# Setup work spread through the first trip, and the last residual sum moved to the vector engine, in a three-stage pipelined ViT tower kernel

A Trainium2 kernel in raw Bass, reviewed for correctness before it was run.

## The reference

~~~python
import numpy as np
import jax
import jax.numpy as jnp
def _softmax(x, axis=-1):
    return jax.nn.softmax(x, axis=axis)
def _gelu(x):
    return jax.nn.gelu(x, approximate=True)
def _silu(x):
    return jax.nn.silu(x)
def _sigmoid(x):
    return jax.nn.sigmoid(x)
def _layernorm(x, axis=-1, eps=1e-05):
    m = jnp.mean(x, axis=axis, keepdims=True)
    v = jnp.var(x, axis=axis, keepdims=True)
    return (x - m) / jnp.sqrt(v + eps)
def _scatter_add(tgt, idx, src, axis=0):
    return tgt.at[idx].add(src)
def _segment_sum(src, seg, n):
    return jax.ops.segment_sum(src, seg, n)
kernel_name = 'mk_vit_tower_cls_d1_tok_img1024_r4_055836'
def setup_inputs(seed: int=0):
    np.random.seed(seed)
    _w = jnp.asarray
    def _rec_inputs():
        import jax
        import jax.numpy as jnp
        _rk = jax.random.key(seed)
        x = -0.00016672 + 0.999947 * jax.random.normal(jax.random.fold_in(_rk, 1), (32, 3, 96, 96), jnp.float32)
        cls_tok = 0.02 * jax.random.normal(jax.random.fold_in(_rk, 5), (1, 1, 256), jnp.float32)
        return (x, cls_tok)
    x, cls_tok = _rec_inputs()
    def _L0_tok_setup():
        import jax, jax.numpy as jnp
        import numpy as np
        DIM = 256
        IMG = 96
        P = 16
        C = 3
        TEMP = 10000.0
        EPS = 1e-05
        PATCH_DIM = C * P * P
        HP = IMG // P
        def layernorm(x, gamma, beta):
            mu = jnp.mean(x, axis=-1, keepdims=True)
            var = jnp.var(x, axis=-1, keepdims=True)
            return (x - mu) * jax.lax.rsqrt(var + EPS) * gamma + beta
        def posemb_sincos_2d(h, w, dim, dtype):
            y, x = jnp.meshgrid(jnp.arange(h), jnp.arange(w), indexing='ij')
            omega = jnp.arange(dim // 4, dtype=jnp.float32) / (dim // 4 - 1)
            omega = 1.0 / TEMP ** omega
            y = y.reshape(-1)[:, None] * omega[None, :]
            x = x.reshape(-1)[:, None] * omega[None, :]
            pe = jnp.concatenate((jnp.sin(x), jnp.cos(x), jnp.sin(y), jnp.cos(y)), axis=1)
            return pe.astype(dtype)
        key = jax.random.key(seed)
        ks = jax.random.split(key, 8)
        B = 64
        img = jax.random.normal(ks[0], (B, C, IMG, IMG), dtype=jnp.float32)
        cls_token = jax.random.normal(ks[1], (1, 1, DIM), dtype=jnp.float32)
        cls_pos_embedding = jax.random.normal(ks[2], (1, 1, DIM), dtype=jnp.float32)
        ln1_g = jnp.ones((PATCH_DIM,), jnp.float32)
        ln1_b = jnp.zeros((PATCH_DIM,), jnp.float32)
        W = jax.random.normal(ks[3], (PATCH_DIM, DIM), dtype=jnp.float32) / np.sqrt(PATCH_DIM)
        bias = jnp.zeros((DIM,), jnp.float32)
        ln2_g = jnp.ones((DIM,), jnp.float32)
        ln2_b = jnp.zeros((DIM,), jnp.float32)
        return {'img': img, 'cls_token': cls_token, 'cls_pos_embedding': cls_pos_embedding, 'ln1_g': ln1_g, 'ln1_b': ln1_b, 'W': W, 'bias': bias, 'ln2_g': ln2_g, 'ln2_b': ln2_b}
    _L0_tok_all = _L0_tok_setup()
    _L0_tok_in = {k: v for k, v in _L0_tok_all.items() if k in ('cls_token', 'cls_pos_embedding', 'ln1_g', 'ln1_b', 'W', 'bias', 'ln2_g', 'ln2_b')}
    del _L0_tok_all
    def _L0_attn_setup():
        import jax, jax.numpy as jnp
        import numpy as np
        B, S, DM, H = (4, 256, 256, 16)
        D = DM // H
        def _split_heads(x):
            return x.reshape(x.shape[0], x.shape[1], H, D).transpose(0, 2, 1, 3)
        key = jax.random.key(seed)
        ks = jax.random.split(key, 16)
        sc = 0.02
        return {'hidden_states': jax.random.normal(ks[0], (B, S, DM), jnp.float32), 'wq': jax.random.normal(ks[1], (DM, DM), jnp.float32) * sc, 'bq': jax.random.normal(ks[2], (DM,), jnp.float32) * sc, 'wk': jax.random.normal(ks[3], (DM, DM), jnp.float32) * sc, 'bk': jax.random.normal(ks[4], (DM,), jnp.float32) * sc, 'wv': jax.random.normal(ks[5], (DM, DM), jnp.float32) * sc, 'bv': jax.random.normal(ks[6], (DM,), jnp.float32) * sc, 'wo': jax.random.normal(ks[7], (DM, DM), jnp.float32) * sc, 'bo': jax.random.normal(ks[8], (DM,), jnp.float32) * sc, 'wfq': jax.random.normal(ks[9], (DM, DM), jnp.float32) * sc, 'bfq': jax.random.normal(ks[10], (DM,), jnp.float32) * sc, 'wfg': jax.random.normal(ks[11], (DM, DM), jnp.float32) * sc, 'bfg': jax.random.normal(ks[12], (DM,), jnp.float32) * sc, 'up': jax.random.normal(ks[13], (H, 1, D), jnp.float32) * sc, 'uz': jax.random.normal(ks[14], (H, 1, D), jnp.float32) * sc}
    _L0_attn_all = _L0_attn_setup()
    _L0_attn_in = {k: v for k, v in _L0_attn_all.items() if k in ('wq', 'bq', 'wk', 'bk', 'wv', 'bv', 'wo', 'bo', 'wfq', 'bfq', 'wfg', 'bfg', 'up', 'uz')}
    del _L0_attn_all
    def _L0_ffn_setup():
        import jax, jax.numpy as jnp
        import numpy as np
        B, S, D, E, H, O = (4, 512, 256, 8, 512, 256)
        key = jax.random.key(seed)
        ks = jax.random.split(key, 8)
        sd = 1.0 / np.sqrt(D)
        sh = 1.0 / np.sqrt(H)
        return {'x': jax.random.normal(ks[0], (B, S, D), dtype=jnp.float32), 'gate_w': jax.random.uniform(ks[1], (D, E), jnp.float32, -sd, sd), 'gate_b': jax.random.uniform(ks[2], (E,), jnp.float32, -sd, sd), 'expert_w': jax.random.uniform(ks[3], (E, D, H), jnp.float32, -sd, sd), 'expert_b': jax.random.uniform(ks[4], (E, H), jnp.float32, -sd, sd), 'out_w': jax.random.uniform(ks[5], (H, O), jnp.float32, -sh, sh), 'out_b': jax.random.uniform(ks[6], (O,), jnp.float32, -sh, sh)}
    _L0_ffn_all = _L0_ffn_setup()
    _L0_ffn_in = {k: v for k, v in _L0_ffn_all.items() if k in ('gate_w', 'gate_b', 'expert_w', 'expert_b', 'out_w', 'out_b')}
    del _L0_ffn_all
    return {'x': x, 'cls_tok': cls_tok, 'L0_tok_cls_token': _L0_tok_in['cls_token'], 'L0_tok_cls_pos_embedding': _L0_tok_in['cls_pos_embedding'], 'L0_tok_ln1_g': _L0_tok_in['ln1_g'], 'L0_tok_ln1_b': _L0_tok_in['ln1_b'], 'L0_tok_W': _L0_tok_in['W'], 'L0_tok_bias': _L0_tok_in['bias'], 'L0_tok_ln2_g': _L0_tok_in['ln2_g'], 'L0_tok_ln2_b': _L0_tok_in['ln2_b'], 'L0_attn_wq': _L0_attn_in['wq'], 'L0_attn_bq': _L0_attn_in['bq'], 'L0_attn_wk': _L0_attn_in['wk'], 'L0_attn_bk': _L0_attn_in['bk'], 'L0_attn_wv': _L0_attn_in['wv'], 'L0_attn_bv': _L0_attn_in['bv'], 'L0_attn_wo': _L0_attn_in['wo'], 'L0_attn_bo': _L0_attn_in['bo'], 'L0_attn_wfq': _L0_attn_in['wfq'], 'L0_attn_bfq': _L0_attn_in['bfq'], 'L0_attn_wfg': _L0_attn_in['wfg'], 'L0_attn_bfg': _L0_attn_in['bfg'], 'L0_attn_up': _L0_attn_in['up'], 'L0_attn_uz': _L0_attn_in['uz'], 'L0_ffn_gate_w': _L0_ffn_in['gate_w'], 'L0_ffn_gate_b': _L0_ffn_in['gate_b'], 'L0_ffn_expert_w': _L0_ffn_in['expert_w'], 'L0_ffn_expert_b': _L0_ffn_in['expert_b'], 'L0_ffn_out_w': _L0_ffn_in['out_w'], 'L0_ffn_out_b': _L0_ffn_in['out_b']}
def reference(x, cls_tok, L0_tok_cls_token, L0_tok_cls_pos_embedding, L0_tok_ln1_g, L0_tok_ln1_b, L0_tok_W, L0_tok_bias, L0_tok_ln2_g, L0_tok_ln2_b, L0_attn_wq, L0_attn_bq, L0_attn_wk, L0_attn_bk, L0_attn_wv, L0_attn_bv, L0_attn_wo, L0_attn_bo, L0_attn_wfq, L0_attn_bfq, L0_attn_wfg, L0_attn_bfg, L0_attn_up, L0_attn_uz, L0_ffn_gate_w, L0_ffn_gate_b, L0_ffn_expert_w, L0_ffn_expert_b, L0_ffn_out_w, L0_ffn_out_b):
    import jax
    import jax.numpy as jnp
    def _L0_tok_ref(img, cls_token, cls_pos_embedding, ln1_g, ln1_b, W, bias, ln2_g, ln2_b):
        import jax, jax.numpy as jnp
        import numpy as np
        DIM = 256
        IMG = 96
        P = 16
        C = 3
        TEMP = 10000.0
        EPS = 1e-05
        PATCH_DIM = C * P * P
        HP = IMG // P
        def layernorm(x, gamma, beta):
            mu = jnp.mean(x, axis=-1, keepdims=True)
            var = jnp.var(x, axis=-1, keepdims=True)
            return (x - mu) * jax.lax.rsqrt(var + EPS) * gamma + beta
        def posemb_sincos_2d(h, w, dim, dtype):
            y, x = jnp.meshgrid(jnp.arange(h), jnp.arange(w), indexing='ij')
            omega = jnp.arange(dim // 4, dtype=jnp.float32) / (dim // 4 - 1)
            omega = 1.0 / TEMP ** omega
            y = y.reshape(-1)[:, None] * omega[None, :]
            x = x.reshape(-1)[:, None] * omega[None, :]
            pe = jnp.concatenate((jnp.sin(x), jnp.cos(x), jnp.sin(y), jnp.cos(y)), axis=1)
            return pe.astype(dtype)
        b = img.shape[0]
        x = img.reshape(b, C, HP, P, HP, P)
        x = jnp.transpose(x, (0, 2, 4, 3, 5, 1))
        x = x.reshape(b, HP, HP, PATCH_DIM)
        x = layernorm(x, ln1_g, ln1_b)
        x = jnp.einsum('bhwp,pd->bhwd', x, W) + bias
        x = layernorm(x, ln2_g, ln2_b)
        pe = posemb_sincos_2d(HP, HP, DIM, x.dtype)
        x = x.reshape(b, HP * HP, DIM) + pe[None]
        cls_tokens = jnp.broadcast_to(cls_token + cls_pos_embedding, (b, 1, DIM))
        return jnp.concatenate((cls_tokens, x), axis=1)
    def _L0_attn_ref(hidden_states, wq, bq, wk, bk, wv, bv, wo, bo, wfq, bfq, wfg, bfg, up, uz):
        import jax, jax.numpy as jnp
        import numpy as np
        B, S, DM, H = (4, 256, 256, 16)
        D = DM // H
        def _split_heads(x):
            return x.reshape(x.shape[0], x.shape[1], H, D).transpose(0, 2, 1, 3)
        key_len = hidden_states.shape[1]
        mixed_q = hidden_states @ wq + bq
        mixed_k = hidden_states @ wk + bk
        mixed_v = hidden_states @ wv + bv
        glo = jnp.mean(mixed_q, axis=1, keepdims=True)
        c = jnp.tanh(mixed_q @ wfq + bfq + (glo @ wfg + bfg))
        c = _split_heads(c)
        p = jnp.sum(c * up[None], axis=-1)
        z = jnp.sum(c * uz[None], axis=-1)
        P = jax.nn.sigmoid(p) * key_len
        Z = jax.nn.sigmoid(z) * key_len
        j = jnp.arange(key_len, dtype=P.dtype)
        G = -(j[None, None, None, :] - P[..., None]) ** 2 * 2.0 / Z[..., None] ** 2
        q = _split_heads(mixed_q)
        k = _split_heads(mixed_k)
        v = _split_heads(mixed_v)
        scores = jnp.einsum('bhqd,bhkd->bhqk', q, k) / jnp.sqrt(jnp.float32(D))
        scores = scores + G
        probs = jax.nn.softmax(scores, axis=-1)
        ctx = jnp.einsum('bhqk,bhkd->bhqd', probs, v)
        ctx = ctx.transpose(0, 2, 1, 3).reshape(ctx.shape[0], key_len, H * D)
        return ctx @ wo + bo
    def _L0_ffn_ref(x, gate_w, gate_b, expert_w, expert_b, out_w, out_b):
        import jax, jax.numpy as jnp
        import numpy as np
        B, S, D, E, H, O = (4, 512, 256, 8, 512, 256)
        Bq, Sq, Dq = x.shape
        xt = x.reshape(-1, Dq)
        logits = xt @ gate_w + gate_b
        idx = jnp.argmax(logits, axis=-1)
        all_out = jnp.einsum('td,edh->teh', xt, expert_w) + expert_b[None]
        onehot = jax.nn.one_hot(idx, expert_w.shape[0], dtype=x.dtype)
        sel = jnp.einsum('te,teh->th', onehot, all_out)
        out = sel @ out_w + out_b
        return out.reshape(Bq, Sq, -1)
    h = _L0_tok_ref(x, L0_tok_cls_token, L0_tok_cls_pos_embedding, L0_tok_ln1_g, L0_tok_ln1_b, L0_tok_W, L0_tok_bias, L0_tok_ln2_g, L0_tok_ln2_b)
    h = jnp.concatenate([jnp.broadcast_to(cls_tok, (h.shape[0], 1, h.shape[2])), h], axis=1)
    h = h + _L0_attn_ref(_layernorm(h, axis=-1), L0_attn_wq, L0_attn_bq, L0_attn_wk, L0_attn_bk, L0_attn_wv, L0_attn_bv, L0_attn_wo, L0_attn_bo, L0_attn_wfq, L0_attn_bfq, L0_attn_wfg, L0_attn_bfg, L0_attn_up, L0_attn_uz)
    h = h + _L0_ffn_ref(_layernorm(h, axis=-1), L0_ffn_gate_w, L0_ffn_gate_b, L0_ffn_expert_w, L0_ffn_expert_b, L0_ffn_out_w, L0_ffn_out_b)
    return h
_drawn_inputs = setup_inputs
def setup_inputs(seed=0):
    import zlib
    import numpy as np
    out = dict(_drawn_inputs(seed))
    spreads = {'L0_tok_ln1_g': (1.0, 0.2),
     'L0_tok_ln1_b': (0.0, 0.1),
     'L0_tok_bias': (0.0, 0.1),
     'L0_tok_ln2_g': (1.0, 0.2),
     'L0_tok_ln2_b': (0.0, 0.1)}
    factors = {'cls_tok': 2.68,
     'L0_attn_wq': 7.269,
     'L0_attn_bq': 8.0,
     'L0_attn_wk': 4.309,
     'L0_attn_bk': 200.0,
     'L0_attn_wfq': 8.0,
     'L0_attn_bfq': 59.738,
     'L0_attn_wfg': 8.0,
     'L0_attn_bfg': 108.588,
     'L0_attn_up': 8.0,
     'L0_attn_uz': 8.0,
     'L0_ffn_expert_b': 3.456,
     'L0_ffn_out_b': 2.788}
    for name, (base, spread) in spreads.items():
        noise = np.random.default_rng([zlib.crc32(name.encode()), seed]).standard_normal(out[name].shape)
        drawn = base * np.exp(spread * noise) if base else spread * noise
        out[name] = jnp.asarray(drawn.astype(out[name].dtype))
    for name, factor in factors.items():
        out[name] = (out[name] * factor).astype(out[name].dtype)
    return out
~~~

## The kernel before

This version passed the check below.

Parts that the change does not touch are left out, as marked.

~~~python
import numpy as np
import concourse.bass as bass
from concourse import mybir
from concourse.alu_op_type import AluOpType as ALU
from contextlib import ExitStack
F32 = mybir.dt.float32
F32R = mybir.dt.float32r
U32 = mybir.dt.uint32
ACT = mybir.ActivationFunctionType
AX = mybir.AxisListType
BATCH, CH, IMG, PATCH = 32, 3, 96, 16
GRID = IMG // PATCH
DIM = 256
PDIM = CH * PATCH * PATCH
KC = DIM // 128
PC = PDIM // 128
SEQ = GRID * GRID + 2
HEADS, HD = 16, 16
HH = HEADS // 2
EXPERTS, HID = 8, 512
HC = HID // 128
IMGS = 3
TOK = IMGS * SEQ
TILES = -(-BATCH // IMGS)
EPS = 1e-5
PAIR = 2 * SEQ
HALF = HH * SEQ
ROOT2 = float(np.sqrt(2.0))
C_ID, C_PE, C_MASK, C_IOTA, C_SEL = 0, 128, 384, 385, 393
C_END = C_SEL + TOK
L_G1, L_B1, L_BQ, L_BK, L_BFQ, L_BFG, L_BV = 0, 6, 12, 14, 16, 18, 20
L_UPZ, L_GATE, L_EB = 22, 86, 102
L_END = L_EB + HC * EXPERTS
R_BIAS, R_G2, R_BO, R_OB, R_GB = 0, 256, 512, 768, 1024
R_END = 1032
def vit_tower(nc, x, w_patch, w_attn, w_exp, w_out, consts, j_values, cols, rows, heads4, out):
    es = ExitStack()
    with es:
        def sb(name, shape, dt=F32):
            return es.enter_context(nc.sbuf_tensor(name, shape, dt))
        def sem(name):
            return es.enter_context(nc.semaphore(name))
# ... lines 43 to 52 left out
        WQ, WK, WV, WFQ, WO, WFG = range(6)
# ... lines 54 to 66 left out
        bias1 = sb("bias1", [TOK, DIM])
        extra = sb("extra", [TOK, DIM])
        bias_o = sb("bias_o", [TOK, DIM])
        nhalf = sb("nhalf", [TOK, 1])
# ... lines 71 to 142 left out
        hotT = sb("hotT", [EXPERTS, TOK], F32R)
        acc = sb("acc", [TOK, 2, DIM])
        biases = wp[:].rearrange("p k d -> p (k d)")[0:TOK, 2 * HEADS * SEQ:2 * HEADS * SEQ + DIM]
        res = sb("res", [TOK, DIM])
        fold_bias = res[0:EXPERTS]
        bank = [es.enter_context(nc.psum_tensor(f"bank{i}", [128, 512], F32)) for i in range(8)]
        ident = cst[:, C_ID:C_ID + 128]
        idtok = cst[0:TOK, C_ID:C_ID + TOK]
        pe_pos = cst[0:TOK, C_PE:C_PE + DIM]
        patch_mask = cst[0:TOK, C_MASK:C_MASK + 1]
        iota8 = cst[0:TOK, C_IOTA:C_IOTA + EXPERTS]
# ... lines 154 to 157 left out
        done = {name: sem("s_" + name) for name in """ld_cst ld_col ld_row ld_head4 ld_wp ld_wa ld_wout ld_j
            zeros nhalf bias_cols wp_hi wp_lo wa_hi wa_lo wb_lo gate_hi gate_lo jmat
            mm_bias1 mm_bias_o mm_extra mm_fb bias1 bias_o extra gamma2 fold_bias fbias_hi fbias_lo
            wexp_hi wexp_lo wout_hi wout_lo mm_fold fold_hi fold_lo table
            ld_x st1 mv1 ve1 rs1 xn mm_xT xT_hi xT_lo mm_y y st2 mv2 ve2 rs2 yg h h_res
            st3 mv3 ve3 rs3 hn mm_hT hT_hi hT_lo mm_qk qt kt q q_hi q_lo q_bd mm_k k k_hi k_lo k_bd
            mm_v v_s v_bd gsum glo_hi glo_lo mm_c craw mm_cT cth mm_pz epz epz1 rp sps spn sp_hi sp_lo mm_spT spT
            mm_g mm_s sq sc smax sd ex ssum rsum pr mm_pT pT mm_ctx ctx_hi ctx_lo mm_o h2
            st4 mv4 ve4 rs4 un mm_uT uT_hi uT_lo mm_lg logit top topi topf hot mm_f acc
            mm_hotT hotT mm_fbias biases res stored""".split()}
        ld_wexp = [sem(f"s_ld_wexp{n}") for n in range(EXPERTS // 2)]
        block = es.enter_context(nc.Block())
        def free(eng, semaphore, n):
            if not (isinstance(n, int) and n <= 0):
                eng.wait_ge(semaphore, n)
        def flat(t):
# ... lines 174 to 181 left out
        def wait_apart(eng, semaphore, n, settled):
            if not isinstance(n, int):
                eng.wait_ge(settled, 1)
            eng.wait_ge(semaphore, n)
# ... lines 186 to 189 left out
        def has_next(i):
            return not (isinstance(i, int) and i >= TILES - 1)
        def pair_weights(n):
            if n % 2 == 0:
                return wexp[:]
            return wa[:].rearrange("p w k d -> p (w k d)")[:, 0:2 * HC * DIM].rearrange("p (e j d) -> p e j d", e=2, j=HC)
        def fold_at(i, place):
            if not isinstance(i, int):
                return ()
            return {(0, "projected"): (0,), (0, "patches"): (1,), (0, "end"): (2,), (1, "patch product"): (3,),
                    (1, "tokens"): (4,), (1, "projected"): (5,), (1, "patches"): (6,), (1, "end"): (7,)}.get((i, place), ())
        def split_at(i, place):
            if not isinstance(i, int):
                return ()
            return {(0, "projected"): (2,), (0, "patches"): (3,), (0, "end"): (4,), (1, "patch product"): (5,),
                    (1, "tokens"): (6,),
                    (1, "context"): (7,)}.get((i, place), ())
        def run(eng, iteration):
            iteration(0, True, False, False)
            iteration(1, True, True, False)
            iteration(2, True, True, True)
            with eng.Fori(3, TILES - 2) as i:
                iteration(i, True, True, True)
            iteration(TILES - 2, True, True, True)
            iteration(TILES - 1, True, True, True)
            iteration(TILES, False, True, True)
            iteration(TILES + 1, False, False, True)
        @block.sync
        def _(sync):
# ... lines 219 to 232 left out
            def iteration(i, a, b, c):
                if a:
                    if isinstance(i, int) and i == 0:
                        sync.wait_ge(done["zeros"], 3)
                    sync.wait_ge(done["k_lo"], i + 1)
                    for hd in range(HH):
                        part = slice(hd * HD, (hd + 1) * HD)
                        sync.dma_start(
                            k_bd[part, :, hd, :].bitcast(F32),
                            k_s[part].rearrange("p a k t -> p (a k) t").bitcast(F32)).then_inc(done["k_bd"], 16)
                    if not (isinstance(i, int) and i >= TILES - 2):
                        patches = x[bass.ds((i + 2) * TOK, TOK), :]
                        sync.wait_ge(done["xn"], i + 2)
# ... lines 246 to 248 left out
                    for g in range(IMGS):
                        for par in range(2):
                            sync.dma_start(v_bd[par * SEQ:(par + 1) * SEQ, g, :],
                                           v_s[g * SEQ:(g + 1) * SEQ, par].rearrange("p a b d -> p (a b d)"))\
                                .then_inc(done["v_bd"], 16)
                if isinstance(i, int) and i == 0:
                    load_experts(3)
                if c:
                    sync.wait_ge(done["res"], i - 1)
                    sync.dma_start(out[bass.ds((i - 2) * TOK, TOK), :], res[:]).then_inc(done["stored"], 16)
            run(sync, iteration)
            sync.wait_ge(done["stored"], 16 * TILES)
        @block.gpsimd
        def _(pool):
# ... lines 263 to 272 left out
            def iteration(i, a, b, c):
                if a:
                    rstd(rs2[:], ve2[:], done["ve2"], done["rs2"], i + 1)
                    rstd(rs3[:], ve3[:], done["ve3"], done["rs3"], i + 1)
                if isinstance(i, int) and i == 0:
                    pool.wait_ge(done["mm_bias_o"], 1)
                    for j in (WFQ, WO, WFG):
# ... lines 280 to 283 left out
                    for n in range(2):
                        pool.wait_ge(done["smax"], 2 * (i - 1) + n + 1)
                        pool.tensor_tensor(half(sd, n), half(sc, n), to_keys(smax, n), ALU.subtract)\
                            .then_inc(done["sd"], 1)
                    for n in range(2):
                        pool.wait_ge(done["rsum"], 2 * (i - 1) + n + 1)
                        if n == 0:
                            free(pool, done["mm_pT"], 2 * (i - 1))
                        pool.tensor_tensor(half(pr, n), half(ex, n), to_keys(rsum, n), ALU.mult)\
                            .then_inc(done["pr"], 1)
                if a:
                    pool.wait_ge(done["q_hi"], i + 1)
                    pool.tensor_tensor(q_lo[:], q[:], q_hi[:].bitcast(F32), ALU.subtract).then_inc(done["q_lo"], 1)
                    if has_next(i):
                        rstd(rs1[:], ve1[:], done["ve1"], done["rs1"], i + 2)
                if b:
                    rstd(rs4[:], ve4[:], done["ve4"], done["rs4"], i)
                if a:
                    if isinstance(i, int) and i == 0:
                        pool.wait_ge(done["bias_o"], 1)
                    pool.wait_ge(done["h"], i + 1)
                    free(pool, done["h2"], i)
                    pool.tensor_tensor(h_res[:], h[:], bias_o[:], ALU.add).then_inc(done["h_res"], 1)
                if c:
                    pool.wait_ge(done["acc"], EXPERTS * (i - 1))
                    free(pool, done["stored"], 16 * (i - 2))
                    pool.tensor_tensor(res[:], acc[:, 0, :], acc[:, 1, :], ALU.add).then_inc(done["res"], 1)
            run(pool, iteration)
        @block.scalar
        def _(act):
            act.dma_start(col[:], cols).then_inc(done["ld_col"], 16)
            act.dma_start(row[:], rows.to_broadcast([TOK, R_END])).then_inc(done["ld_row"], 16)
            act.dma_start(head4[:], heads4).then_inc(done["ld_head4"], 16)
            act.dma_start(sd[0:4 * HEADS].rearrange("p h t -> p (h t)"), j_values).then_inc(done["ld_j"], 16)
            act.dma_start(wout[:], w_out).then_inc(done["ld_wout"], 16)
            act.wait_ge(done["nhalf"], 1)
            act.activation(epz[:, 0:1], nhalf[:], ACT.Exp).then_inc(done["table"], 1)
            act.wait_ge(done["ld_col"], 16)
            act.wait_ge(done["ld_wp"], 16)
            for j in range(PC):
                act.activation(wp_hi[:, j, :], wp[:, j, :], ACT.Copy,
                               scale=col[:, L_G1 + j:L_G1 + j + 1]).then_inc(done["wp_hi"], 1)
            def attention_weights():
                act.wait_ge(done["ld_wa"], 16)
                for j in range(6):
                    act.copy(wa_hi[:, j], wa[:, j]).then_inc(done["wa_hi"], 1)
            def rest_of_weights():
# ... lines 331 to 357 left out
            def iteration(i, a, b, c):
                first = isinstance(i, int) and i == 0
                def exponentials():
                    for n in range(2):
# ... lines 362 to 365 left out
                def probabilities(n):
# ... lines 367 to 369 left out
                    act.copy(flat(pT[:, n * HH // 2:(n + 1) * HH // 2, :]), bank[6 + n][0:PAIR, 0:HH // 2 * TOK])\
                        .then_inc(done["pT"], 1)
                if first:
                    patches_hi(0, 0)
                    patches_hi(1, 0)
                    attention_weights()
                if b:
                    act.wait_ge(done["mm_spT"], i)
# ... lines 378 to 382 left out
                if b:
                    for n in range(2):
# ... lines 385 to 387 left out
                        act.activation(flat(sq[:, n * HH:(n + 1) * HH, :]), bank[6 + n][0:TOK, 0:HALF], ACT.Square)\
                            .then_inc(done["sq"], 1)
                if isinstance(i, int) and i < 2:
                    fold(i, "patch product")
                if a:
                    act.wait_ge(done["mm_hT"], i + 1)
                    free(act, done["mm_v"], i)
                    act.copy(flat(hT_hi[:]), bank[0][:, 0:KC * TOK]).then_inc(done["hT_hi"], 1)
                if first:
                    rest_of_weights()
                if b:
# ... lines 399 to 415 left out
                if a:
                    if first:
                        act.wait_ge(done["bias_cols"], 2)
                        act.wait_ge(done["zeros"], 3)
# ... lines 420 to 441 left out
                if c:
                    act.wait_ge(done["mm_fbias"], i - 1)
                    free(act, done["res"], i - 2)
                    act.copy(biases, bank[5][0:TOK, 0:DIM]).then_inc(done["biases"], 1)
                fold(i, "projected")
# ... lines 447 to 457 left out
                if a:
# ... lines 459 to 464 left out
                    act.activation(epz[:], bank[4][0:TOK, DIM:DIM + 2 * HEADS], ACT.Exp, scale=-1.0).then_inc(done["epz"], 1)
                    if first:
                        act.wait_ge(done["zeros"], 3)
                    for part, t in enumerate((q_hi, q_lo)):
                        for j in range(KC):
                            ins = act.copy(diag(q_bd, KC * part + j), images(t.bitcast(F32), j))
                    ins.then_inc(done["q_bd"], 1)
                fold(i, "end")
            run(act, iteration)
        @block.tensor
        def _(pe):
            def mm3(o, left, right):
                last = len(left) - 1
                for n, ((lh, ll), (rh, rl)) in enumerate(zip(left, right)):
                    pe.matmul(o, lh, rh, start=(n == 0), stop=False)
                    pe.matmul(o, lh, rl, start=False, stop=False)
                    ins = pe.matmul(o, ll, rh, start=False, stop=(n == last))
                return ins
            def fixed_terms():
                pe.wait_ge(done["ld_col"], 16)
                pe.wait_ge(done["ld_wp"], 16)
                for j in range(PC):
                    ins = pe.matmul(bank[4][0:TOK, 0:DIM], col[:, L_B1 + j:L_B1 + j + 1].to_broadcast([128, TOK]),
                                    wp[:, j, :], start=(j == 0), stop=(j == PC - 1))
                ins.then_inc(done["mm_bias1"], 1)
                pe.wait_ge(done["ld_head4"], 16)
                pe.matmul(bank[3][0:TOK, 0:DIM], sel4, head4[:], start=True, stop=True).then_inc(done["mm_extra"], 1)
            def biases_through():
                pe.wait_ge(done["ld_wa"], 16)
                for j in range(KC):
                    ins = pe.matmul(bank[5][0:TOK, 0:DIM], col[:, L_BV + j:L_BV + j + 1].to_broadcast([128, TOK]),
                                    wa[:, WO, j, :], start=(j == 0), stop=(j == KC - 1))
                ins.then_inc(done["mm_bias_o"], 1)
                pe.wait_ge(done["ld_wout"], 16)
                for j in range(HC):
                    ins = pe.matmul(bank[7][0:EXPERTS, 0:DIM], ebT[:, j, :], wout[:, j, :],
                                    start=(j == 0), stop=(j == HC - 1))
                ins.then_inc(done["mm_fb"], 1)
            def fold(i, place):
                for e in fold_at(i, place):
                    if e == 0:
                        pe.wait_ge(done["wout_lo"], 1)
                    pe.wait_ge(done["wexp_lo"], e + 1)
                    if e >= 2:
                        pe.wait_ge(done["fold_lo"], e - 1)
                    for m in range(KC):
                        part = slice(m * 128, (m + 1) * 128)
                        ins = mm3(bank[2 + e % 2][:, m * DIM:(m + 1) * DIM],
                                  [(wexp_hi[:, e % 2, j, part], wexp_lo[:, e % 2, j, part]) for j in range(HC)],
                                  [(wout_hi[:, j, :], wout_lo[:, j, :]) for j in range(HC)])
                    ins.then_inc(done["mm_fold"], 1)
# ... lines 516 to 521 left out
            def iteration(i, a, b, c):
                first = isinstance(i, int) and i == 0
                hT = [(hT_hi[:, j, :], hT_lo[:, j, :]) for j in range(KC)]
                uT = [(uT_hi[:, j, :], uT_lo[:, j, :]) for j in range(KC)]
# ... lines 526 to 530 left out
                def experts(*which):
                    for e in which:
# ... lines 533 to 535 left out
                        if e % 2:
                            ins.then_inc(done["mm_f"], 1)
                if first:
                    pe.wait_ge(done["ld_cst"], 16)
                    transpose_patches(0, 0)
# ... lines 541 to 543 left out
                if a:
                    pe.wait_ge(done["xT_lo"], 2 * (i + 1))
                    mm3(bank[0][0:TOK, 0:DIM], [(xT_hi[:, j, :], xT_lo[:, j, :]) for j in range(PC)],
                        [(wp_hi[:, j, :], wp_lo[:, j, :]) for j in range(PC)]).then_inc(done["mm_y"], 1)
                if first:
                    biases_through()
                if b:
                    if isinstance(i, int) and i == 1:
                        pe.wait_ge(done["extra"], 1)
                        pe.wait_ge(done["fold_bias"], 1)
                        pe.wait_ge(done["jmat"], 1)
# ... lines 555 to 574 left out
                if c:
                    pe.wait_ge(done["uT_lo"], i - 1)
                    pe.wait_ge(done["sq"], 2 * i if b else 2 * TILES)
                    if isinstance(i, int) and i == 2:
                        pe.wait_ge(done["fold_lo"], EXPERTS)
                    mm3(bank[7][0:TOK, DIM:DIM + EXPERTS], uT,
                        [(gate_hi[:, j, :], gate_lo[:, j, :]) for j in range(KC)]).then_inc(done["mm_lg"], 1)
                    experts(0, 1)
                    free(pe, done["acc"], EXPERTS * (i - 2))
                    experts(2)
                fold(i, "patch product")
# ... lines 586 to 591 left out
                if a:
                    if first:
                        pe.wait_ge(done["wa_lo"], 2)
                    pe.wait_ge(done["hT_lo"], i + 1)
                    mm3(bank[1][0:TOK, 0:2 * DIM].rearrange("p (w d) -> p w d", w=2), hT,
                        [(wa_hi[:, WQ:WK + 1, j, :], wa_lo[:, WQ:WK + 1, j, :]) for j in range(KC)])\
                        .then_inc(done["mm_qk"], 1)
                if a:
                    if first:
                        pe.wait_ge(done["wa_lo"], 3)
                    mm3(bank[0][0:TOK, 0:DIM], hT, [(wa_hi[:, WV, j, :], wa_lo[:, WV, j, :]) for j in range(KC)])\
# ... lines 603 to 610 left out
                if c:
                    pe.wait_ge(done["acc"], EXPERTS * (i - 2) + 2)
                    experts(4)
                fold(i, "projected")
# ... lines 615 to 628 left out
                if a:
                    pe.wait_ge(done["v_s"], i + 1)
                    pe.wait_ge(done["q_lo"], i + 1)
                    pe.wait_ge(done["glo_lo"], i + 1)
                    if first:
                        pe.wait_ge(done["wb_lo"], 3)
                    mm3(bank[0][0:TOK, 0:DIM], [(q_hi[:, j, :], q_lo[:, j, :]) for j in range(KC)] +
# ... lines 636 to 658 left out
                if c:
                    pe.wait_ge(done["acc"], EXPERTS * (i - 2) + 4)
                    experts(6)
                if b:
# ... lines 663 to 678 left out
        def _(dve):
            def stats(in_ap, st, s_st, mv, s_mv, ve, s_ve, n, between=None):
# ... lines 681 to 685 left out
                dve.wait_ge(s_mv, n)
                dve.tensor_scalar(ve[:], mv[:, 1:2], EPS, None, ALU.add).then_inc(s_ve, 1)
            def normalise(o, in_ap, mv, rs, s_rs, n, result):
                dve.wait_ge(s_rs, n)
                dve.tensor_scalar(o, in_ap, mv[:, 0:1], rs[:], ALU.subtract, ALU.mult).then_inc(result, 1)
            def ln1(n, between=None):
# ... lines 692 to 696 left out
                    between()
                wait_apart(dve, done["st1"], n, done["ve1"])
                dve.bn_aggr(mv1[:], st1[:].rearrange("p a b -> p (a b)")).then_inc(done["mv1"], 1)
                dve.wait_ge(done["mv1"], n)
                dve.tensor_scalar(ve1[:], mv1[:, 1:2], EPS, None, ALU.add).then_inc(done["ve1"], 1)
            ln1(1)
            dve.wait_ge(done["ld_col"], 16)
            dve.tensor_scalar(bk4[:], col[:, L_BK:L_BK + KC], 0.25, None, ALU.mult).then_inc(done["bias_cols"], 1)
            dve.tensor_tensor(bf[:], col[:, L_BFQ:L_BFQ + KC], col[:, L_BFG:L_BFG + KC], ALU.add)\
                .then_inc(done["bias_cols"], 1)
            normalise(xn[:], xt[:], mv1, rs1, done["rs1"], 1, done["xn"])
            dve.wait_ge(done["ld_wp"], 16)
            for j in range(PC):
                dve.wait_ge(done["wp_hi"], j + 1)
                dve.scalar_tensor_tensor(wp_lo[:, j, :], wp[:, j, :], col[:, L_G1 + j:L_G1 + j + 1],
                                         wp_hi[:, j, :].bitcast(F32), ALU.mult, ALU.subtract).then_inc(done["wp_lo"], 1)
            def fixed_terms():
                dve.wait_ge(done["ld_row"], 16)
                dve.wait_ge(done["ld_cst"], 16)
                dve.tensor_scalar(gamma2[:], row[:, R_G2:R_G2 + DIM], patch_mask, None, ALU.mult).then_inc(done["gamma2"], 1)
                dve.wait_ge(done["mm_bias1"], 1)
                dve.tensor_tensor(bias1[:], bank[4][0:TOK, 0:DIM], row[:, R_BIAS:R_BIAS + DIM], ALU.add)\
                    .then_inc(done["bias1"], 1)
                dve.wait_ge(done["mm_extra"], 1)
                dve.tensor_tensor(extra[:], bank[3][0:TOK, 0:DIM], pe_pos, ALU.add).then_inc(done["extra"], 1)
            def attention_weights(*which):
                for j in which:
                    dve.wait_ge(done["wa_hi"], j + 1)
                    dve.tensor_tensor(wa_lo[:, j], wa[:, j], wa_hi[:, j].bitcast(F32), ALU.subtract)\
                        .then_inc(done["wa_lo"], 1)
            def weights_of_stage_c():
                dve.wait_ge(done["mm_bias_o"], 1)
                dve.tensor_tensor(bias_o[:], bank[5][0:TOK, 0:DIM], row[:, R_BO:R_BO + DIM], ALU.add)\
                    .then_inc(done["bias_o"], 1)
                dve.wait_ge(done["mm_fb"], 1)
                dve.tensor_tensor(fold_bias, bank[7][0:EXPERTS, 0:DIM], row[0:EXPERTS, R_OB:R_OB + DIM], ALU.add)\
                    .then_inc(done["fold_bias"], 1)
                dve.wait_ge(done["wout_hi"], 1)
                dve.tensor_tensor(wout_lo[:], wout[:], wout_hi[:].bitcast(F32), ALU.subtract).then_inc(done["wout_lo"], 1)
                expert_lo(0)
                expert_lo(1)
                dve.wait_ge(done["fold_bias"], 1)
                dve.tensor_copy(fbias_hi[:], fold_bias).then_inc(done["fbias_hi"], 1)
                dve.wait_ge(done["fbias_hi"], 1)
                dve.tensor_tensor(fbias_lo[:], fold_bias, fbias_hi[:].bitcast(F32), ALU.subtract)\
                    .then_inc(done["fbias_lo"], 1)
                dve.tensor_tensor(gate_lo[:], gate, gate_hi[:].bitcast(F32), ALU.subtract).then_inc(done["gate_lo"], 1)
            def expert_lo(e):
                dve.wait_ge(done["wexp_hi"], e + 1)
                if e >= 2:
                    dve.wait_ge(done["mm_fold"], e - 1)
                dve.tensor_tensor(wexp_lo[:, e % 2], pair_weights(e // 2)[:, e % 2],
                                  wexp_hi[:, e % 2].bitcast(F32), ALU.subtract).then_inc(done["wexp_lo"], 1)
            def fold(i, place):
                for e in fold_at(i, place):
                    dve.wait_ge(done["fold_hi"], e + 1)
                    o, hi = (t[:, e].rearrange("p k d -> p (k d)") for t in (fold_lo, fold_hi))
                    dve.tensor_tensor(o, bank[2 + e % 2][:, :], hi.bitcast(F32), ALU.subtract).then_inc(done["fold_lo"], 1)
                for e in split_at(i, place):
                    expert_lo(e)
            def split_lo(t_lo, t_hi, psum, s_hi, n, result):
                dve.wait_ge(s_hi, n)
                dve.tensor_tensor(t_lo, psum, t_hi.bitcast(F32), ALU.subtract).then_inc(result, 1)
            def patches_lo(n, tile):
                split_lo(flat(xT_lo[:, 3 * n:3 * n + 3, :]), flat(xT_hi[:, 3 * n:3 * n + 3, :]),
                         bank[6 * n][:, 0:3 * TOK], done["xT_hi"], 2 * tile + n + 1, done["xT_lo"])
            def iteration(i, a, b, c):
                first = isinstance(i, int) and i == 0
                def experts(n, only=None):
                    if only is None or only == 2 * n:
                        dve.wait_ge(done["mm_f"], 4 * (i - 2) + n + 1)
                    for e in (2 * n, 2 * n + 1) if only is None else (only,):
                        psum = bank[2 + n % 2][0:TOK, (e % 2) * DIM:(e % 2 + 1) * DIM]
                        which = 1 if e in (3, 5, 7) else 0
                        before = acc[:, which, :]
                        if e == 0:
                            before = h2[:]
# ... lines 774 to 776 left out
                        else:
                            dve.wait_ge(done["acc"], EXPERTS * (i - 2) + (e if e <= 2 else e - 1))
                        dve.scalar_tensor_tensor(acc[:, which, :], psum, hot[:, e:e + 1], before,
                                                 ALU.mult, ALU.add).then_inc(done["acc"], 1)
                def scores(n):
                    dve.wait_ge(done["mm_s"], 2 * (i - 1) + n + 1)
                    dve.wait_ge(done["sq"], 2 * (i - 1) + n + 1)
                    dve.tensor_tensor(flat(sc[:, n * HH:(n + 1) * HH, :]), bank[4 + n][0:TOK, 0:HALF],
                                      flat(sq[:, n * HH:(n + 1) * HH, :]), ALU.subtract).then_inc(done["sc"], 1)
                def means_of_q():
                    dve.wait_ge(done["q"], i + 1)
                    dve.tensor_reduce(gsum[:], q[:].rearrange("p k (g t) -> p k g t", g=IMGS), AX.X, ALU.add)\
                        .then_inc(done["gsum"], 1)
                def uT_lo_part():
                    if c:
                        split_lo(flat(uT_lo[:]), flat(uT_hi[:]), bank[2][:, 0:KC * TOK], done["uT_hi"], i - 1,
                                 done["uT_lo"])
                def maxima(n):
                    dve.wait_ge(done["sc"], 2 * (i - 1) + n + 1)
                    dve.tensor_reduce(half(smax, n), half(sc, n), AX.X, ALU.max).then_inc(done["smax"], 1)
                def maxima0():
                    if b:
                        maxima(0)
                if first:
                    patches_lo(0, 0)
                    patches_lo(1, 0)
                    fixed_terms()
                    dve.wait_ge(done["bias1"], 1)
                    dve.wait_ge(done["extra"], 1)
                    dve.wait_ge(done["gamma2"], 1)
                if a:
                    dve.wait_ge(done["mm_y"], i + 1)
                    dve.tensor_tensor(y[:], bank[0][0:TOK, 0:DIM], bias1[:], ALU.add).then_inc(done["y"], 1)
                if a:
                    dve.wait_ge(done["y"], i + 1)
                    stats(y[:], st2[:], done["st2"], mv2, done["mv2"], ve2, done["ve2"], i + 1,
                          between=uT_lo_part)
                    dve.scalar_tensor_tensor(yg[:], y[:], mv2[:, 0:1], gamma2[:],
                                             ALU.subtract, ALU.mult).then_inc(done["yg"], 1)
                else:
                    uT_lo_part()
                if b:
                    scores(0)
                if a:
                    dve.wait_ge(done["rs2"], i + 1)
                    dve.wait_ge(done["yg"], i + 1)
                    free(dve, done["h_res"], i)
                    dve.scalar_tensor_tensor(h[:], yg[:], rs2[:], extra[:], ALU.mult, ALU.add).then_inc(done["h"], 1)
                    dve.wait_ge(done["h"], i + 1)
                    stats(h[:], st3[:], done["st3"], mv3, done["mv3"], ve3, done["ve3"], i + 1,
                          between=maxima0)
                else:
                    maxima0()
                if b:
                    scores(1)
                if c:
                    dve.wait_ge(done["mm_lg"], i - 1)
                    dve.tensor_tensor(logit[:], bank[7][0:TOK, DIM:DIM + EXPERTS], row[:, R_GB:R_GB + EXPERTS], ALU.add)\
                        .then_inc(done["logit"], 1)
                if a:
                    normalise(hn[:], h[:], mv3, rs3, done["rs3"], i + 1, done["hn"])
                if b:
                    maxima(1)
                if c:
                    wait_apart(dve, done["logit"], i - 1, done["ve1"])
                    dve.max(top[:], logit[:]).then_inc(done["top"], 1)
                if first:
                    attention_weights(WQ, WK)
                if a:
                    split_lo(flat(hT_lo[:]), flat(hT_hi[:]), bank[0][:, 0:KC * TOK], done["hT_hi"], i + 1,
                             done["hT_lo"])
                if first:
                    attention_weights(WV)
                    weights_of_stage_c()
                fold(i, "patch product")
                fold(i, "tokens")
                if c:
                    wait_apart(dve, done["top"], i - 1, done["ve1"])
                    dve.max_index(topi[:], top[:], logit[:]).then_inc(done["topi"], 1)
                    dve.wait_ge(done["topi"], i - 1)
                    dve.tensor_copy(topf[:], topi[:, 0:1]).then_inc(done["topf"], 1)
                    dve.wait_ge(done["topf"], i - 1)
                    dve.tensor_scalar(hot[:], iota8, topf[:], None, ALU.is_equal).then_inc(done["hot"], 1)
                if b:
                    for n in range(2):
                        dve.wait_ge(done["ex"], 2 * (i - 1) + n + 1)
                        dve.tensor_reduce(half(ssum, n), half(ex, n), AX.X, ALU.add).then_inc(done["ssum"], 1)
                    for n in range(2):
                        dve.wait_ge(done["ssum"], 2 * (i - 1) + n + 1)
                        dve.reciprocal(half(rsum, n), half(ssum, n)).then_inc(done["rsum"], 1)
                if c:
                    dve.wait_ge(done["hot"], i - 1)
                    free(dve, done["res"], i - 2)
                    experts(0)
                if a and has_next(i):
                    ln1(i + 2, between=means_of_q)
                elif a:
                    means_of_q()
                if a:
                    dve.wait_ge(done["glo_hi"], i + 1)
                    dve.scalar_tensor_tensor(glo_lo[:].rearrange("p k g t -> p (k g) t"), means(), 1.0 / SEQ,
                                             glo_hi[:].rearrange("p k g t -> p (k g) t").bitcast(F32),
                                             ALU.mult, ALU.subtract).then_inc(done["glo_lo"], 1)
                if c:
                    experts(1, 2)
                if a:
                    dve.wait_ge(done["k_hi"], i + 1)
                    dve.tensor_tensor(k_s[:, 1], k[:], k_s[:, 0].bitcast(F32), ALU.subtract).then_inc(done["k_lo"], 1)
                if a:
                    if has_next(i):
                        normalise(xn[:], xt[:], mv1, rs1, done["rs1"], i + 2, done["xn"])
                if c:
                    experts(1, 3)
                if c:
                    experts(2)
                fold(i, "projected")
                if b:
                    split_lo(flat(ctx_lo[:]), flat(ctx_hi[:]), bank[4][:, 0:KC * TOK], done["ctx_hi"], i,
                             done["ctx_lo"])
                if a and has_next(i):
                    patches_lo(0, i + 1)
                    patches_lo(1, i + 1)
                fold(i, "context")
                fold(i, "patches")
                if b:
                    dve.wait_ge(done["mm_o"], i)
                    dve.wait_ge(done["h_res"], i)
                    dve.tensor_tensor(h2[:], bank[5][0:TOK, 0:DIM], h_res[:], ALU.add).then_inc(done["h2"], 1)
                if a:
                    dve.wait_ge(done["epz"], i + 1)
                    dve.tensor_scalar(epz1[:], epz[:, HEADS:2 * HEADS], 1.0, None, ALU.add).then_inc(done["epz1"], 1)
                    dve.tensor_scalar(sp[:, 0:HEADS], epz[:, 0:HEADS], 1.0, ROOT2 / SEQ, ALU.add, ALU.mult)\
                        .then_inc(done["sps"], 1)
                if b:
                    dve.wait_ge(done["h2"], i)
                    stats(h2[:], st4[:], done["st4"], mv4, done["mv4"], ve4, done["ve4"], i)
                if a:
                    dve.wait_ge(done["epz1"], i + 1)
                    dve.reciprocal(rp[:], epz1[:]).then_inc(done["rp"], 1)
                    dve.wait_ge(done["sps"], i + 1)
                    dve.wait_ge(done["rp"], i + 1)
                    dve.scalar_tensor_tensor(sp[:, HEADS:2 * HEADS], sp[:, 0:HEADS], -float(SEQ), rp[:],
                                             ALU.mult, ALU.mult).then_inc(done["spn"], 1)
                if a:
                    dve.wait_ge(done["spn"], i + 1)
                    dve.tensor_copy(sp4[:, 0:2 * HEADS], sp[:]).then_inc(done["sp_hi"], 1)
                    dve.wait_ge(done["sp_hi"], i + 1)
                    dve.tensor_tensor(sp4[:, 2 * HEADS:4 * HEADS], sp[:], sp4[:, 0:2 * HEADS].bitcast(F32), ALU.subtract)\
                        .then_inc(done["sp_lo"], 1)
                if b:
                    normalise(un[:], h2[:], mv4, rs4, done["rs4"], i, done["un"])
                fold(i, "end")
                if c:
                    experts(3)
            run(dve, iteration)
def _constants():
    c = np.zeros((128, C_END), np.float32)
    jm = np.zeros((4 * HEADS, HEADS * SEQ), np.float32)
    c[:, C_ID:C_ID + 128] = np.eye(128)
    omega = np.arange(DIM // 4, dtype=np.float32) / np.float32(DIM // 4 - 1)
    omega = (np.float32(1.0) / np.float32(10000.0) ** omega).astype(np.float32)
    yy, xx = np.meshgrid(np.arange(GRID), np.arange(GRID), indexing="ij")
    yo = yy.reshape(-1)[:, None].astype(np.float32) * omega[None]
    xo = xx.reshape(-1)[:, None].astype(np.float32) * omega[None]
    pe = np.concatenate((np.sin(xo), np.cos(xo), np.sin(yo), np.cos(yo)), axis=1)
    for g in range(IMGS):
        c[g * SEQ + 2:(g + 1) * SEQ, C_PE:C_PE + DIM] = pe
        c[g * SEQ + 2:(g + 1) * SEQ, C_MASK] = 1.0
        c[0, C_SEL + g * SEQ + 2:C_SEL + (g + 1) * SEQ] = 1.0
        c[1, C_SEL + g * SEQ] = 1.0
        c[2:4, C_SEL + g * SEQ + 1] = 1.0
    for hd in range(HEADS):
        at = slice(hd * SEQ, (hd + 1) * SEQ)
        for part in range(2):
            jm[2 * HEADS * part + hd, at] = np.arange(SEQ)
            jm[2 * HEADS * part + HEADS + hd, at] = 1.0
    c[:, C_IOTA:C_IOTA + EXPERTS] = np.arange(EXPERTS)
    return c, jm
def kernel(**inputs):
# ... lines 956 to 959 left out
    x = t["x"].reshape(BATCH, CH, GRID, PATCH, GRID, PATCH).transpose(0, 2, 4, 1, 3, 5).reshape(BATCH, GRID * GRID, PDIM)
    xr = np.zeros((TILES * IMGS, SEQ, PDIM), f)
    xr[:BATCH, 2:] = x
    def chunks(w):
# ... lines 964 to 985 left out
    arrays = {
        "x_in": xr.reshape(TILES * TOK, PDIM), "w_patch": chunks(patch_order(t["L0_tok_W"])), "w_attn": w_attn,
        "w_exp": w_exp, "w_out": chunks(t["L0_ffn_out_w"]), "consts": consts, "j_values": jm, "cols": cols, "rows": rows,
        "heads4": heads4,
# ... lines 990 to 992 left out
    args = [nc.dram_tensor(k, v.shape, F32, kind="ExternalInput").ap() for k, v in arrays.items()]
    args.append(nc.dram_tensor("out", (TILES * TOK, DIM), F32, kind="ExternalOutput").ap())
# ... lines 995 to 998 left out
~~~

## The change

The change shortens both ends of the pipeline. In the first trip, the class-token and position term `extra`, the low halves of the query and key weights, and part of the stage-C weight preparation move to places where the vector engine would otherwise wait, and the tensor engine issues `mm_extra` after the first patch product. In the last trip, the vector engine, which has just finished the expert accumulation, forms `res` itself instead of handing it to GpSimd.

~~~diff
--- before.py
+++ after.py
@@ -303,9 +303,9 @@
                         pool.wait_ge(done["bias_o"], 1)
                     pool.wait_ge(done["h"], i + 1)
                     free(pool, done["h2"], i)
                     pool.tensor_tensor(h_res[:], h[:], bias_o[:], ALU.add).then_inc(done["h_res"], 1)
-                if c:
+                if c and not (isinstance(i, int) and i == TILES + 1):
                     pool.wait_ge(done["acc"], EXPERTS * (i - 1))
                     free(pool, done["stored"], 16 * (i - 2))
                     pool.tensor_tensor(res[:], acc[:, 0, :], acc[:, 1, :], ALU.add).then_inc(done["res"], 1)
             run(pool, iteration)
@@ -486,11 +486,11 @@
                 for j in range(PC):
                     ins = pe.matmul(bank[4][0:TOK, 0:DIM], col[:, L_B1 + j:L_B1 + j + 1].to_broadcast([128, TOK]),
                                     wp[:, j, :], start=(j == 0), stop=(j == PC - 1))
                 ins.then_inc(done["mm_bias1"], 1)
+            def biases_through():
                 pe.wait_ge(done["ld_head4"], 16)
                 pe.matmul(bank[3][0:TOK, 0:DIM], sel4, head4[:], start=True, stop=True).then_inc(done["mm_extra"], 1)
-            def biases_through():
                 pe.wait_ge(done["ld_wa"], 16)
                 for j in range(KC):
                     ins = pe.matmul(bank[5][0:TOK, 0:DIM], col[:, L_BV + j:L_BV + j + 1].to_broadcast([128, TOK]),
                                     wa[:, WO, j, :], start=(j == 0), stop=(j == KC - 1))
@@ -716,10 +716,8 @@
                 dve.tensor_scalar(gamma2[:], row[:, R_G2:R_G2 + DIM], patch_mask, None, ALU.mult).then_inc(done["gamma2"], 1)
                 dve.wait_ge(done["mm_bias1"], 1)
                 dve.tensor_tensor(bias1[:], bank[4][0:TOK, 0:DIM], row[:, R_BIAS:R_BIAS + DIM], ALU.add)\
                     .then_inc(done["bias1"], 1)
-                dve.wait_ge(done["mm_extra"], 1)
-                dve.tensor_tensor(extra[:], bank[3][0:TOK, 0:DIM], pe_pos, ALU.add).then_inc(done["extra"], 1)
             def attention_weights(*which):
                 for j in which:
                     dve.wait_ge(done["wa_hi"], j + 1)
                     dve.tensor_tensor(wa_lo[:, j], wa[:, j], wa_hi[:, j].bitcast(F32), ALU.subtract)\
@@ -733,8 +731,9 @@
                     .then_inc(done["fold_bias"], 1)
                 dve.wait_ge(done["wout_hi"], 1)
                 dve.tensor_tensor(wout_lo[:], wout[:], wout_hi[:].bitcast(F32), ALU.subtract).then_inc(done["wout_lo"], 1)
                 expert_lo(0)
+            def more_weights_of_stage_c():
                 expert_lo(1)
                 dve.wait_ge(done["fold_bias"], 1)
                 dve.tensor_copy(fbias_hi[:], fold_bias).then_inc(done["fbias_hi"], 1)
                 dve.wait_ge(done["fbias_hi"], 1)
@@ -801,9 +800,8 @@
                     patches_lo(0, 0)
                     patches_lo(1, 0)
                     fixed_terms()
                     dve.wait_ge(done["bias1"], 1)
-                    dve.wait_ge(done["extra"], 1)
                     dve.wait_ge(done["gamma2"], 1)
                 if a:
                     dve.wait_ge(done["mm_y"], i + 1)
                     dve.tensor_tensor(y[:], bank[0][0:TOK, 0:DIM], bias1[:], ALU.add).then_inc(done["y"], 1)
@@ -817,15 +815,22 @@
                     uT_lo_part()
                 if b:
                     scores(0)
                 if a:
+                    if first:
+                        attention_weights(WQ)
+                        dve.wait_ge(done["mm_extra"], 1)
+                        dve.tensor_tensor(extra[:], bank[3][0:TOK, 0:DIM], pe_pos, ALU.add).then_inc(done["extra"], 1)
+                        dve.wait_ge(done["extra"], 1)
                     dve.wait_ge(done["rs2"], i + 1)
                     dve.wait_ge(done["yg"], i + 1)
                     free(dve, done["h_res"], i)
                     dve.scalar_tensor_tensor(h[:], yg[:], rs2[:], extra[:], ALU.mult, ALU.add).then_inc(done["h"], 1)
                     dve.wait_ge(done["h"], i + 1)
                     stats(h[:], st3[:], done["st3"], mv3, done["mv3"], ve3, done["ve3"], i + 1,
                           between=maxima0)
+                    if first:
+                        attention_weights(WK)
                 else:
                     maxima0()
                 if b:
                     scores(1)
@@ -839,10 +844,8 @@
                     maxima(1)
                 if c:
                     wait_apart(dve, done["logit"], i - 1, done["ve1"])
                     dve.max(top[:], logit[:]).then_inc(done["top"], 1)
-                if first:
-                    attention_weights(WQ, WK)
                 if a:
                     split_lo(flat(hT_lo[:]), flat(hT_hi[:]), bank[0][:, 0:KC * TOK], done["hT_hi"], i + 1,
                              done["hT_lo"])
                 if first:
@@ -888,8 +891,10 @@
                 if c:
                     experts(1, 3)
                 if c:
                     experts(2)
+                if first:
+                    more_weights_of_stage_c()
                 fold(i, "projected")
                 if b:
                     split_lo(flat(ctx_lo[:]), flat(ctx_hi[:]), bank[4][:, 0:KC * TOK], done["ctx_hi"], i,
                              done["ctx_lo"])
@@ -927,8 +932,12 @@
                     normalise(un[:], h2[:], mv4, rs4, done["rs4"], i, done["un"])
                 fold(i, "end")
                 if c:
                     experts(3)
+                if isinstance(i, int) and i == TILES + 1:
+                    dve.wait_ge(done["acc"], EXPERTS * TILES)
+                    dve.wait_ge(done["stored"], 16 * (i - 2))
+                    dve.tensor_tensor(res[:], acc[:, 0, :], acc[:, 1, :], ALU.add).then_inc(done["res"], 1)
             run(dve, iteration)
 def _constants():
     c = np.zeros((128, C_END), np.float32)
     jm = np.zeros((4 * HEADS, HEADS * SEQ), np.float32)
~~~

## The check

The check is the build for the chip, then a run in the instruction-level simulator with its race detector on. The run must end, and the outputs must be finite and agree with the reference within bounds. The ways it can end:

A. it passes
B. a data race: two accesses to the same memory (SBUF, PSUM or DRAM) that nothing orders, a PSUM bank conflict among them
C. a semaphore race: a wait that different increments can meet, or an increment or clear that is not ordered with a wait and can change what the wait sees
D. deadlock or hang: instructions wait on each other for ever, whether the build finds the cycle, the simulator stops, or the run times out
E. NaN or inf turns up in an output or on the way
F. wrong values: finite, but they differ from the reference by more than the check allows
G. a read of memory that was never written or still holds another tile's data, or an access out of bounds
H. the build refuses the kernel: no space, an operand or instruction that the hardware rules do not allow, or a check of the builder such as low-precision accumulation
I. the chip stops the program with an error

## The review, before the run

**Final `res` (least trusted: `done["res"]` now has two producers).**
- TILES is 11. Pool increments `res` in trips 2 to 11, which gives 10. In trip 12 its guard skips and DVE adds the 11th. Sync's last wait is `i - 1` = 11, so the counts agree.
- DVE first waits for `acc` at 88. Eight increments over 11 trips, 2 to 12, give exactly 88, and `experts(3)` precedes the wait.
- DVE also waits for `stored` at 16*10 = 160. The tenth store is issued only after sync saw `res >= 10`, which needs Pool's last increment. Pool's write, the store's read and DVE's write of `res` are therefore chained, and the two producers' increments are ordered.
- Trip-12 waits on `res >= 10`: DVE's `free(dve, done["res"], i - 2)` comes earlier in its own program. Act's wait precedes its write of `biases`, which feeds the expert accumulation, so it also precedes DVE's increment.
- In the `Fori` trips `i` is not an int, so both new tests fall through to the old path. Trips 9 to 12 are unrolled.

**`mm_extra` and bank 3.**
- PE writes bank 3 after `mm_y`. DVE waits for `mm_extra`, adds, waits for `extra`, then computes `h`. All trips read `extra` after that.
- PE's next operations in trip 0 are on banks 5 and 7. The `hT` transposes need `hn`, hence `h`, hence the finished read of bank 3.
- `fold` of expert 1 writes bank 3 only after `wexp_lo >= 2`, which DVE produces later still.
- `sel4` is covered by the `ld_cst` wait at PE's start, and `ld_head4` moved together with the matmul. `head4[:]` is used like a separate tensor. Its allocation is not shown; an alias of `yg` would race, which looks unlikely.
- No cycle: DVE produces `xT_lo` and `bias1` before `mm_y`, and `mm_extra` needs nothing from DVE beyond that.
- `mm_bias1` keeps its own wait on bank 4.

**`attention_weights`.**
- The order is still WQ, WK, WV, so `wa_lo` counts 1, 2, 3 mean the same weights to PE.
- Act makes `wa_hi` after `patches_hi`, before it needs `mm_hT`, so DVE's earlier waits do not close a loop.
- Reading `wa` earlier only helps the later expert load into `wa`.

**`more_weights_of_stage_c`.**
- `expert_lo(0)` and `wout_lo` stay early, so PE's fold 0 at "projected" can run.
- Fold 1 at "patches" waits for `wexp_lo >= 2`, which DVE now produces just before its own "projected" fold. DVE needs only `wexp_hi >= 2` there, and the `e >= 2` wait on `mm_fold` does not apply to expert 1.
- `expert_lo(2)` follows, so `wexp_lo` counts stay in expert order.
- `fbias` and `gate_lo` still precede every `fold_lo`. PE's trip-2 wait `fold_lo >= EXPERTS` covers them.
- `fold_bias` lives in `res`, which is first overwritten in trip 2, long after this read.
- The body of `load_experts` and the call for pair 2 are not shown. A reload of `wexp` must wait for both splits of pair 0, so sync may now stall longer. That deadlocks only if the load of patch tile 1 sits behind it, since DVE's `ln1(2)` now comes before `expert_lo(1)`. The tile-1 load needs only the very early `xn >= 1`, and the `k_bd` and `v_bd` copies are consumed in trip 1, so this is improbable.

**Numerics, layouts, reads of unwritten memory.** Operands and formulas are unchanged. The last `res` is the same fp32 sum on another engine. All operands start at partition 0, and each DVE addition takes at most one PSUM input. The same-engine uses of `extra` and `acc` have waits.

Chances: A 88%, B 3%, C 3%, D 4%, E 0.3%, F 0.7%, G 0.4%, H 0.4%, I 0.2%.

Forecast: A

## The result

The version passed the check.

## Which parts matter

Each of these was run through the same check:

- the change without its part at lines 490 to 721 (from `pe.wait_ge(done["ld_head4"], 16)`) of the kernel before: failed with a data race ("RaceCondition: Single-core race (core 0) / READ(extra) without proper synchronization with prior op WRITE(extra) which is DVE instruction #25, but this READ is only synchronized with DVE instructions through #23. / Prior Instruction I-2462 : DVE TensorTensor wait:S[s_mm_extra]>=1 out=[dt.float32@extra_set:[[256, 114], [1, 256]]] in=[dt.float32@bank3_set:[[512, 114], [1, 256]], dt.float32@cst_set+128:[[507, 114], [1, 256]]] op=AluOpType.add  update:S[s_extra]++1")
- the change without its part at lines 821 to 821 (from `dve.wait_ge(done["rs2"], i + 1)`) of the kernel before: read memory that it had not written, or went out of bounds ("RuntimeError: Attempt to read data for sbuf tensor extra (id: 30) accessed memory that's uninitialized")
- the change without its part at lines 892 to 931 (from `fold(i, "projected")`) of the kernel before: read memory that it had not written, or went out of bounds ("RuntimeError: Attempt to read data for sbuf tensor wexp_lo (id: 20) accessed memory that's uninitialized")

## Why

**`extra` has exactly one write and one increment.** In trip 0 the vector engine waits for `mm_extra`, adds into `extra[:]`, and then runs `dve.wait_ge(done["extra"], 1)` before the `scalar_tensor_tensor` that makes `h`. That wait covers the write because the older add in `fixed_terms` was removed.

The run that kept the older add, with PE's `mm_extra` also back in its old place, decides this. There `extra` is written twice, and the first increment already meets the wait for 1. The detector reported a READ of `extra` synchronised "only" through DVE instruction #23, with the write at #25. Code order fits: in trip 0, where `b` and `c` are false, the vector instructions run `yg`, then one `wa_lo`, then the second add. If the second add is #25, `yg` is #23, and `dve.wait_ge(done["yg"], i + 1)` is what reaches #23.

Without the new block, nothing writes `extra`. The simulator then refused the read as uninitialised.

**The split of expert 1 comes before the split of expert 2.** `more_weights_of_stage_c()` stands before `fold(i, "projected")`, and that fold calls `expert_lo(2)` through `split_at`. PE's fold of expert 1 waits for `wexp_lo` to reach `e + 1`, which is 2.

A count does not name its producer. The run with the two insertions at lines 892 to 931 left out read unwritten `wexp_lo`. This fits `expert_lo(2)` supplying the second increment after filling half 0, so that PE read half 1 unwritten. That run also lacked the final `res` sum, but the tensor named is `wexp_lo`.

**Bank 3 is free again before it is reused.** `mm_extra` writes bank 3, and the fold of expert 1 uses `bank[2 + e % 2]`, also bank 3. That fold needs the second `wexp_lo` increment. The vector engine issues it in trip 0 after its own wait for `extra`, so the read of bank 3 is finished. A second order runs through `hT_lo`, which follows `h` and which PE awaits before its "projected" fold.

**The last `res` has one producer per trip.**
- TILES is 11. Pool sums in trips 2 to 11, giving ten increments, and skips trip 12.
- The vector engine gives the eleventh increment, and sync waits for `i - 1`, which is 11 in trip 12.
- `acc` receives eight increments in each of trips 2 to 12, so `EXPERTS * TILES`, or 88, is reached by the last expert.
- `dve.wait_ge(done["stored"], 16 * (i - 2))` is 160. Only ten stores have been issued by then, because the eleventh needs `res` at 11. The count can therefore be met only when all ten have landed.
- The tenth store needs `res` at 10, so the vector engine's increment follows Pool's last one.

Dropping the `stored` wait would let the sum overwrite `res` under the tenth store. Keeping Pool's trip-12 sum would give two writers. Neither was run.

**`fold_bias` lives in `res[0:EXPERTS]`.** The moved reads of it are still in trip 0, and the first sum into `res` comes in trip 2, after `acc` has reached 8.

**Not settled.** No run isolates Pool's new guard, the final `res` sum or the moves of `attention_weights`. Some expert loading and several PE and scalar sections are left out above, so for those the pass itself is the evidence. No timing is shown.

## On a chip

The pass leaves open whether the moved work shortens the kernel at all, since no timing is shown. The reuse of `res` rests on the code's 160 on `stored` and on the Trainium skill's "DMA: Bandwidth & Descriptors" page, which says that only the full count of 16 per transfer means the data has landed; no chip run is shown.

## The review in hindsight

The forecast was right. Two steps decided it. For the handover of `res`, the review counted ten Pool increments plus one from the vector engine against sync's 11, and used `stored` at 160 to order the two producers. For the expert weights, it saw that `expert_lo(2)` follows, "so `wexp_lo` counts stay in expert order". The run that read unwritten `wexp_lo` fits exactly that dependence.

There is one real gap. For `extra` the review says that DVE "waits for `extra`, then computes `h`". It never says that a wait for 1 is sound only because the old add in `fixed_terms` is gone. The run that kept that add raced at this wait. The two diff hunks, one removing an increment and one adding it, would have shown the dependence before any run.

The place it trusted least, the two producers of `res`, was reasonable to single out. None of the part-removal runs tests it alone.

## What to carry to other kernels

When work on one semaphore is moved, list every increment of it in the new order and check that each wait can be met only by the increment it was written for. A duplicated producer let a wait for 1 pass early on `extra`. Leaving out the split of an earlier expert ended in a read of unwritten `wexp_lo`, which fits a later increment meeting the count. When a write moves to another place, check that the old one is gone and that every reader is ordered after the new one by a wait or an explicit drain, on the same engine too.
